# A change to a kernel

A Trainium2 kernel in raw Bass for eight cores. Each change is traced through the code before it is run; then its result is given, and at the end why.

## The inputs

From the reference program:

~~~python
kernel_name = 'mk_vit_tower_d1_tok_img512_r4_0fbce1'
~~~

The reference program's inputs, by name, type and shape, before any split over the cores:

~~~text
x: float32 [16, 128, 60, 108]
L0_tok_W: float32 [128, 6272]
L0_tok_b: float32 [128]
L0_attn_qkv_w: float32 [384, 128]
L0_attn_qkv_b: float32 [384]
L0_attn_out_w: float32 [128, 128]
L0_attn_out_b: float32 [128]
L0_ffn_ln1_g: float32 [128]
L0_ffn_ln1_b: float32 [128]
L0_ffn_Wq: float32 [128, 128]
L0_ffn_bq: float32 [128]
L0_ffn_Wk: float32 [128, 128]
L0_ffn_bk: float32 [128]
L0_ffn_Wv: float32 [128, 128]
L0_ffn_bv: float32 [128]
L0_ffn_Wo: float32 [128, 128]
L0_ffn_bo: float32 [128]
L0_ffn_gate_W: float32 [128, 8]
L0_ffn_gate_b: float32 [8]
L0_ffn_W1: float32 [8, 128, 512]
L0_ffn_b1: float32 [8, 512]
L0_ffn_W2: float32 [8, 512, 128]
L0_ffn_b2: float32 [8, 128]
~~~

## The kernel

This version passes the check below. Parts that the changes do not touch are left out, as marked.

~~~python
from contextlib import ExitStack
import numpy as np
import concourse.bass as bass
from concourse import mybir
F32 = mybir.dt.float32
F32R = mybir.dt.float32r
BF16 = mybir.dt.bfloat16
I32 = mybir.dt.int32
ALU = mybir.AluOpType
ACT = mybir.ActivationFunctionType
AX = mybir.AxisListType
CORES = 8
B_ALL, C, HI, WI = 16, 128, 60, 108
B = B_ALL // CORES
KH, STRIDE, PAD = 7, 3, 3
HO, WO = (HI + 2 * PAD - KH) // STRIDE + 1, (WI + 2 * PAD - KH) // STRIDE + 1
TAPS = KH * KH
L = HO * WO
HL = L // 2
H, HD = 8, C // 8
KB = 120
NB = L // KB
HB = NB // 2
GH = 4
NG = H // GH
# ... lines 26 to 35 stand in the diff
EPS = 1e-5
SCALE = 1.0 / float(HD) ** 0.5
SLOTS = KB
TILES = (L + E * (SLOTS - 1)) // SLOTS
GROUPS = ((0, 4), (4, 3), (7, 3), (10, 3))
assert GROUPS[-1][0] + GROUPS[-1][1] == TILES
GW = GROUPS[0][1] * SLOTS
# ... lines 43 to 47 left out
CHUNKS = (((0, 11), (11, 10), (21, 10)), ((27, 11), (38, 11), (49, 11)))
FIRST_ROW = (-PAD, STRIDE * HROWS - PAD)
CH = len(CHUNKS[0])
# ... lines 51 to 62 stand in the diff
MAX0_AT, MAX0_TAPS = 52, 38
ROWS_AFTER = 6
def unit(u):
    return u // NG % B, u // (NG * B), u % NG
# ... lines 67 to 92 stand in the diff
            step, _, hf = name.partition(".")
# ... lines 94 to 96 left out
        at = (u - 2 * n) * STEPS + s
        if -STEPS <= at < 4 * STEPS:
            yield i, l, at
def unit_stacked(u):
    return ((1, 0), (0, 1), (1, 1))[u // 2]
def chain_no(i, l):
    return l * B + i
# ... lines 104 to 118 left out
DVE_AT = (
# ... lines 120 to 125 left out
    {"add.0": (-3, 1), "centre.0": (-1, 1), "add.1": (2, 1), "centre.1": (3, 0), "split.0": (5, 1),
     "split.1": (6, 0), "choose": (8, 1), "place": (9, 1), "assign": (10, 0), "into.0": (10, 1),
# ... lines 128 to 137 stand in the diff
     "moved.2": (19, 1), "moved.3": (20, 1)},
    {"inverse.0": (-1, 1), "tokens.0": (2, 0), "inverse.1": (4, 1), "tokens.1": (5, 1), "exp": (8, 1),
     "moved.0": (11, 0), "load.0": (11, 1), "slots.0": (11, 1), "slots.1": (12, 0), "load.1": (12, 1),
     "load.2": (14, 1), "load.3": (14, 1), "moved.1": (15, 1), "moved.2": (19, 1), "moved.3": (22, 0),
# ... lines 142 to 151 stand in the diff
PICK_AT = 8
# ... lines 153 to 160 left out
def beside(table, u, s, place):
    for i, l, at in chains(u, s):
        for name, where in table[l + (l == ATT and i == B - 1)].items():
            if where == (at, place):
# ... lines 165 to 185 stand in the diff
        for half in range(2):
            use(f"conv{i}.{half}", "CV")
    for t in range(2 * TAPS):
        for step, n in first_chain(t):
# ... lines 190 to 199 stand in the diff
                use(name)
    for u in range(UNITS):
        for qh in range(2):
# ... lines 203 to 205 left out
    for u in range(UNITS + 4):
        for s in range(STEPS):
            for place in range(2):
                for step, n, i, l in beside(PE_AT, u, s, place):
# ... lines 210 to 216 stand in the diff
    return table
USES = slot_uses()
def slot(name):
    return USES[name][0]
def filled(name):
# ... lines 222 to 229 stand in the diff
    "q1": [C, C], "k1": [C, C], "v1": [C, C], "bv1": [KB, C], "o0": [C, NG, C], "o1": [C, NG, C],
    "gate_w": [C, E], "gate_b": [KB, NB, E], "key": [KB, NB, E], "b1": [C, E * FB], "b2": [1, E * C],
    "ones": [C, C], "earlier": [KB, KB], "steps": [KB, E, NB], "first": [KB, E, E], "last": [1, E, E],
# ... lines 233 to 239 stand in the diff
    with ExitStack() as ctx:
        def sb(name, shape, dt=F32):
            return ctx.enter_context(nc.sbuf_tensor(name, shape, dt))
        def psum(name, shape):
            return ctx.enter_context(nc.psum_tensor(name, shape, F32))
        def sem(name):
            return ctx.enter_context(nc.semaphore(name))
        def halves(ap):
# ... lines 248 to 268 stand in the diff
        expert = [sb(f"expert{i}", [1, TILES], I32) for i in range(B)]
# ... lines 270 to 277 stand in the diff
        row_parts = sb("row_parts", [KB, 2, NB, C], F32R)
        with ExitStack() as early:
            def sb_conv(name, shape, dt=F32):
                return early.enter_context(nc.sbuf_tensor(name, shape, dt, side="right"))
# ... lines 282 to 284 left out
            x_parts = sb_conv("x_parts", [C, 2, 2, XSIZE], F32R)
# ... lines 286 to 298 stand in the diff
        P = [halves(t[0:KB, :]) for t in P_all]
        w2_tile = [t[:, 0:FF].rearrange("p (f n) -> p f n", f=FB) for t in P_all[0:2]]
# ... lines 301 to 310 left out
        def raw_and_parts(m, hf, c):
            row0, rows = CHUNKS[hf][c]
# ... lines 313 to 327 stand in the diff
        w_high, w_split = sem("w_high"), sem("w_split")
        consts_loaded, late_loaded, cleared = sem("consts_loaded"), sem("late_loaded"), sem("cleared")
        raw_in = [sem(f"raw_in{n}") for n in range(len(raw_buffers))]
        x_high, x_split = sem("x_high"), sem("x_split")
        full = {s: sem(f"{s}_full") for s in BANKS}
# ... lines 333 to 342 stand in the diff
        gate_step, gate_exp = sem("gate_step"), sem("gate_exp")
        rows_high, rows_split = sem("rows_high"), sem("rows_split")
        w1_picked, w2_picked = sem("w1_picked"), sem("w2_picked")
        into_ready, back_ready, moved_back = sem("into_ready"), sem("back_ready"), sem("moved_back")
        out_high, out_split = sem("out_high"), sem("out_split")
        weighted_out, y_ready, stored = sem("weighted_out"), sem("y_ready"), sem("stored")
# ... lines 349 to 367 stand in the diff
            def load_rows(m, hf, c):
                row0, rows = CHUNKS[hf][c]
                n = (m * 2 + hf) * CH + c
                if n > 2:
                    sp.wait_ge(x_split, n - 1)
# ... lines 373 to 379 left out
            def load_late(experts):
                for e in experts:
                    sp.dma_start(w1[:, e, :], consts["w1"][:, e, :]).then_inc(late_loaded, 16)
                    sp.dma_start(w2[:, FB * e:FB * (e + 1), :], consts["w2"][:, FB * e:FB * (e + 1), :]).then_inc(late_loaded, 16)
# ... lines 384 to 389 left out
            for name in LOADS:
                sp.dma_start(K[name][:], consts[name]).then_inc(consts_loaded, 16)
            for m, hf in ((0, 1), (1, 0), (1, 1)):
# ... lines 393 to 401 stand in the diff
                sp.dma_start(out[i], y[i][:]).then_inc(stored, 16)
            sp.wait_ge(stored, B * 16)
        @block.tensor
        def _(pe):
            def mm(out_ap, lhsT, rhs, start=True, stop=True, **kw):
                return nc.tensor.matmul(out_ap, lhsT, rhs, start=start, stop=stop, skip_group_check=True, **kw)
            def free(use):
                pe.wait_ge(read[slot(use)], before(use))
# ... lines 410 to 451 left out
            def out_half(l, i, hf):
# ... lines 453 to 457 left out
                for g in range(NG):
                    last = mm(half(use), K[f"o{a}"][:, g, :], on[g][:, cols(hf)], start=(g == 0), stop=(g == NG - 1))
# ... lines 460 to 509 stand in the diff
                pe.wait_ge(tok_ready, i * 2 + hf + 1)
                free(use)
# ... lines 512 to 560 left out
            def down(i, t):
# ... lines 562 to 570 left out
                last.then_inc(full[slot(use)], 1)
            def bring_back(i, t):
                n = i * TILES + t
                pe.wait_ge(out_split, n + 1)
# ... lines 575 to 581 stand in the diff
                                  start=(t == 0 and part == 0), stop=(t == TILES - 1 and part == 1))
                last.then_inc(moved_back, 1)
            pe.wait_ge(cleared, CLEARED)
# ... lines 585 to 588 left out
            for t in range(2 * TAPS):
                conv_tap(1, t // TAPS, t % TAPS)
                for step, hf in first_chain(t):
# ... lines 592 to 595 left out
                    else:
# ... lines 597 to 606 stand in the diff
                        out_half(l, i, n)
                    elif step == "mean":
# ... lines 609 to 619 left out
                    elif step in ("slots", "weights"):
# ... lines 621 to 648 stand in the diff
                        stage(*tile_at(g - lag))
# ... lines 650 to 652 left out
        def _(act):
# ... lines 654 to 667 left out
            def evacuate(i, name, hf):
# ... lines 669 to 671 left out
                nc.scalar.activation(qk[:, z, cols(hf)], half(use), ACT.Identity, bias=vec(f"{name}1")).then_inc(read[slot(use)], 1)
            def high(i, a, hf):
                c = chain_no(i, a)
                if a == 0:
                    act.wait_ge(rope_ready, (2 * i + hf + 1) * 2)
# ... lines 677 to 703 stand in the diff
                k = u * 2 + qh
# ... lines 705 to 707 left out
                nc.scalar.activation(sums[:], sums[:], ACT.Exp, scale=-1.0).then_inc(inverse_ready, 1)
# ... lines 709 to 749 left out
            nc.scalar.activation(minus[:], K["ident"][0:KB, 0:KB], ACT.Copy, scale=-1.0).then_inc(minus_ready, 1)
            evac_conv(0, 0)
            evac_conv(0, 1)
            for hf in range(2):
# ... lines 754 to 767 stand in the diff
                for t in group_tiles(g):
                    picked[i, t] = nc.scalar.value_load(expert[i][:, t:t + 1], min_val=0, max_val=E - 1)
            def chain_steps(u, s, place):
                for step, n, i, l in beside(ACT_AT, u, s, place):
                    if step == "inverse":
                        inverse_deviation(l, i, n)
                    elif step in PIECES:
# ... lines 775 to 782 stand in the diff
                        gate_exps(i)
# ... lines 784 to 789 left out
                    elif step == "load":
# ... lines 791 to 818 stand in the diff
                    hidden(*tile_at(g))
# ... lines 820 to 824 left out
        def _(dve):
# ... lines 826 to 853 left out
            def turn(i, name, hf):
# ... lines 855 to 866 left out
                if turned:
                    for part in (name[0], name):
                        use = f"{part}0.{i}.{hf}"
                        dve.wait_ge(read[slot(use)], filled(use))
                    nc.vector.tensor_tensor(qk[:, z, cols(hf)], xc[:, cols(hf)], sq[:, cols(hf)], ALU.add).then_inc(rope_ready, 1)
# ... lines 872 to 878 stand in the diff
                                        K[f"bv{l}"][:, :].rearrange("p (h d) -> p h d", d=HD).unsqueeze(1).to_broadcast([KB, HB, H, HD]),
# ... lines 880 to 897 stand in the diff
                hold(dve)
                nc.vector.stream_shuffle(sums[:], o_sb[:], [HD + r % HD for r in range(32)]).then_inc(sums_ready, 1)
# ... lines 900 to 952 left out
                nc.vector.tensor_tensor(share, tiles.unsqueeze(1).to_broadcast([KB, E, E]), K["first"][:], ALU.mult).then_inc(gate_step, 1)
# ... lines 954 to 968 left out
                nc.vector.tensor_tensor(share[0:1], tiles[0:1].unsqueeze(1).to_broadcast([1, E, E]), K["last"][:], ALU.mult).then_inc(gate_step, 1)
# ... lines 970 to 988 left out
            def into_slots(i, g):
# ... lines 990 to 992 left out
                    dve.wait_ge(full["CV"], filled(use))
# ... lines 994 to 1001 stand in the diff
                if t == 0:
                    dve.wait_ge(read["CV"], filled(f"slots.1.{i}"))
                if n >= 3:
                    dve.wait_ge(moved_back, n - 2)
                nc.vector.tensor_scalar(back[n % 3][:], slot_line[i], K["slot_no"][:, t:t + 1], None, ALU.is_equal).then_inc(back_ready, 1)
# ... lines 1007 to 1049 left out
            def chain_steps(u, s, place):
                for step, n, i, l in beside(DVE_AT, u, s, place):
# ... lines 1052 to 1068 left out
                        assign_tiles(i)
                    elif step == "diagonal":
# ... lines 1071 to 1088 stand in the diff
                if tile_at(g):
# ... lines 1090 to 1098 left out
        def _(pool):
            for hf in range(2):
                for part in range(2):
                    t = x_part(hf, part).bitcast(F32)
                    pad, inner = ((slice(0, PAD), slice(PAD, XROWS)), (slice(XROWS - 1, XROWS), slice(0, XROWS - 1)))[hf]
                    nc.gpsimd.memset(t[:, pad, :, :], 0.0).then_inc(cleared, 1)
# ... lines 1105 to 1145 stand in the diff
                if p >= 0:
                    pool.wait_ge(full["CV"], filled(f"out{p // B + 1}.{p % B}.{qh}"))
                hold(pool)
                nc.gpsimd.tensor_tensor(on[u % NG][:, cols(qh)], o_sb[:], sums[:], ALU.mult).then_inc(on_ready, 1)
# ... lines 1150 to 1153 left out
            ones(0)
# ... lines 1155 to 1164 stand in the diff
            def chain_steps(u, s):
                for where in range(2):
# ... lines 1167 to 1174 stand in the diff
                n = i * TILES + t
# ... lines 1176 to 1179 left out
                if n >= 2:
                    use = f"up{(n - 2) // TILES}.{(n - 2) % TILES}"
                    pool.wait_ge(full[slot(use)], filled(use))
                    hold(pool)
# ... lines 1184 to 1191 stand in the diff
                    if s == NB + 2:
# ... lines 1193 to 1207 left out
def layouts(p):
# ... lines 1209 to 1218 left out
    def rows(v):
        return np.broadcast_to(v, (KB, C))
    def const(shape, values):
        return np.broadcast_to(np.asarray(values, np.float32), shape)
# ... lines 1223 to 1228 left out
    consts = {
# ... lines 1230 to 1240 left out
        "ones": const((C, C), 1.0), "earlier": np.triu(np.ones((KB, KB), np.float32), 1),
# ... lines 1242 to 1248 stand in the diff
def kernel(**inputs):
# ... lines 1250 to 1263 left out
~~~

## The check

Each version is built for the chip and then run in the instruction-level simulator with its race detector on. The run must end, and the outputs must be finite and agree with the reference within bounds. A version can fail by a data race, a semaphore race, a deadlock, NaN or inf, wrong values, a read of memory that it has not written, or a refusal by the build. The simulator fills memory that was never written with NaN and refuses most reads of bytes that still belong to an earlier tile. The race detector takes semaphore waits and drains, with what follows from them, as order. Queue order serves between TensorE's matmuls and transposes, except in the row-tile case below; on another engine it does not order a compute instruction's write after an earlier compute instruction's read, whatever the distance. It also counts as data races, when nothing orders them, two engines on one PSUM bank and 32-partition quadrant, reads included; two matmuls from different row tiles of one tiling mode into one bank and quadrant; and two Pool instructions in which different Q7 cores both read or both write the same 16 partitions, the cores being counted from each operand's start partition. A wait on an engine's compute instruction covers its earlier compute instructions. Most reads of SBUF or PSUM bytes last written under another tensor's name are refused, padding included.

## Change 1, to the kernel above

~~~diff
--- before.py
+++ after.py
@@ -26,10 +26,9 @@
 ATT = 2
 UNITS = ATT * B * NG
 STEPS = 2 * NB
-PAIRS = GH * NB
-MAXIMA = 2 * PAIRS
-HEAD_MAXIMA = 2 * NB
-RING = 6
+GP = GH // 2
+MAXIMA = GP * NB * 2
+RING = 3
 NP = 4
 E, FF = 8, 4 * C
 FB = FF // C
@@ -51,12 +50,14 @@
 RAW_ROWS = 11
 W_CHUNKS = ((0, 8), (8, 16), (16, 24), (24, 32), (32, 40), (40, TAPS))
 BIG_TAPS = 40
-TERMS = ((0, 0), (0, 1), (1, 0), (1, 1), (0, 2), (2, 0))
-FIRST_LOW = 4
+TERMS = ((0, 0), (0, 1), (1, 0))
 SROWS = HD * len(TERMS)
-MAXROW = C - 3
-STACK_IN = 16 * len(TERMS)
-PART_STEPS = 5
+MAX_PARTS = 2
+TROWS = C // 2
+KROWS = SROWS + MAX_PARTS
+STACK_IN = 2 * 16 * len(TERMS)
+ROWS_IN = 16 * GH
+PIECE = HL // 2
 PIECES = ("q", "qp", "k", "kp", "v")
 FIRST_AT = {"mean.0": 4, "mean.1": 5, "var.0": 11, "var.1": 12} | {
     f"{name}.{hf}": 18 + len(PIECES) * hf + n for hf in range(2) for n, name in enumerate(PIECES)}
@@ -67,26 +68,24 @@
 def first_max(t):
     lo, hi = (min(max(0, at - MAX0_AT), MAX0_TAPS) for at in (t, t + 1))
     return range(lo * MAXIMA // MAX0_TAPS, hi * MAXIMA // MAX0_TAPS)
-AHEAD = (0, 0, 0, 0, 0, 0, 2, 0)
-MAX_STEPS = ((0, 10), (1, 9))
-def first_heads(t):
-    ready = {j: next(tap for tap in range(2 * TAPS) if HEAD_MAXIMA * (j + 1) - 1 in first_max(tap)) + ROWS_AFTER for j in range(GH)}
-    return [j for j in range(GH) if min(ready[j], 2 * TAPS) == t]
+ROWS0_AT = MAX0_AT + MAX0_TAPS + ROWS_AFTER
+EVEN_STEPS, ODD_STEPS, ROWS_LAG = (0, 9), (9, 19), 1
+def max_steps(v):
+    if v == 1:
+        return 0, 9
+    start, end = ODD_STEPS if v % 2 else EVEN_STEPS
+    base = (v - 1 - v % 2) * STEPS
+    return base + start, base + end
 def next_max(u, s):
-    if u + 1 >= UNITS:
-        return range(0), range(0)
-    start, steps = MAX_STEPS[u % 2]
-    n = MAXIMA - AHEAD[u]
-    lo, hi = min(max(s - start, 0), steps), min(max(s + 1 - start, 0), steps)
-    return range(AHEAD[u] if s == 0 else 0), range(AHEAD[u] + lo * n // steps, AHEAD[u] + hi * n // steps)
-def heads_of(*maxima):
-    return [n // HEAD_MAXIMA for some in maxima for n in some if n % HEAD_MAXIMA == HEAD_MAXIMA - 1]
-def heads_in(u, s):
-    if s == 0 and u == 0:
-        return 0, range(0)
-    if s == 0:
-        return u, heads_of(*next_max(u - 1, STEPS - 1))
-    return u + 1, heads_of(*next_max(u, s - 1))
+    at, found = u * STEPS + s, []
+    for v in range(1, UNITS):
+        start, end = max_steps(v)
+        if start <= at < end:
+            lo, hi = ((at + d - start) * MAXIMA // (end - start) for d in range(2))
+            found += [(v, n) for n in range(lo, hi)]
+    return found
+def rows_at(u, s):
+    return [v for v in range(1, UNITS) if max_steps(v)[1] - 1 + ROWS_LAG == u * STEPS + s]
 def first_chain(t):
     for name, at in FIRST_AT.items():
         if at == t:
@@ -128,10 +127,9 @@
      "diagonal.0": (11, 0), "into.1": (13, 0), "into.2": (15, 1), "into.3": (19, 0), "diagonal.1": (23, 0)},
 )
 ACT_AT = (
-    {"inverse.0": (2, 0), "inverse.1": (3, 0), "high.0": (5, 1), "middle.0": (7, 0), "high.1": (8, 1),
-     "middle.1": (9, 1)},
-    {"inverse.0": (0, 0), "q.0": (1, 0), "k.0": (2, 0), "high.0": (2, 1), "middle.0": (4, 0),
-     "inverse.1": (5, 0), "q.1": (7, 0), "k.1": (8, 0), "high.1": (8, 1), "middle.1": (9, 0)},
+    {"inverse.0": (2, 0), "inverse.1": (3, 0), "high.0": (5, 1), "high.1": (8, 1)},
+    {"inverse.0": (0, 0), "q.0": (1, 0), "k.0": (2, 0), "high.0": (2, 1),
+     "inverse.1": (5, 0), "q.1": (7, 0), "k.1": (8, 0), "high.1": (8, 1)},
     {"inverse.0": (0, 0), "tokens.0": (3, 1), "inverse.1": (5, 0), "tokens.1": (6, 0), "exp": (10, 1),
      "slots.0": (14, 0), "load.0": (14, 1), "slots.1": (15, 0), "load.1": (15, 1), "weights.0": (16, 0),
      "load.2": (16, 1), "weights.1": (17, 0), "load.3": (17, 1), "moved.0": (18, 0), "moved.1": (19, 0),
@@ -142,10 +140,8 @@
      "weights.0": (24, 0), "weights.1": (25, 1)},
 )
 POOL_AT = (
-    {"normalise.0": (2, 1), "normalise.1": (3, 0), "rest.0": (6, 0), "low.0": (7, 0), "rest.1": (8, 1),
-     "low.1": (9, 1)},
-    {"normalise.0": (0, 0), "rest.0": (2, 1), "low.0": (4, 0), "normalise.1": (5, 1), "rest.1": (8, 1),
-     "low.1": (9, 1)},
+    {"normalise.0": (2, 1), "normalise.1": (3, 0), "low.0": (6, 0), "low.1": (8, 1)},
+    {"normalise.0": (0, 0), "low.0": (2, 1), "normalise.1": (5, 1), "low.1": (8, 1)},
     {"normalise.0": (0, 1), "normalise.1": (5, 1)},
     {"normalise.0": (-1, 1), "normalise.1": (5, 1)},
 )
@@ -165,21 +161,18 @@
                 step, _, number = name.partition(".")
                 yield step, int(number or 0), i, l
 GATE_STEPS, HOT_STEP, SLOT_STEP, EXPERT_STEP, SPREAD_STEP = 22, 6, 15, 20, 21
-def row_uses(u, heads):
-    return [f"rows{u}.{j}.{hf}" for j in heads for hf in range(2)]
 def step_uses(u, s):
-    ahead, more = ([f"max{u + 1}.{n}" for n in some] for some in next_max(u, s))
-    rows = row_uses(*heads_in(u, s))
-    order = ahead + (rows if s == 0 else [])
-    for j in range(GH):
-        order += [f"s{u}.{s}.{j}"] + more[j:j + 1]
-    return order + more[GH:] + (rows if s else [])
+    some = [f"max{v}.{n}" for v, n in next_max(u, s)]
+    order = []
+    for pp in range(GP):
+        order += [f"s{u}.{s}.{pp}"] + some[pp:pp + 1]
+    return order + some[GP:] + [f"rows{v}" for v in rows_at(u, s)]
 def slot_uses():
     table, used, ring = {}, {}, 0
     def use(name, at=None):
         nonlocal ring
         if at is None:
-            at, ring = f"T{ring % RING}", ring + 1
+            at, ring = f"D{ring % RING}", ring + 1
         table[name] = (at, used.get(at, 0))
         used[at] = used.get(at, 0) + 1
     for i in range(B):
@@ -190,10 +183,8 @@
             use(f"{step}0.0.{n}")
         for n in first_max(t):
             use(f"max0.{n}")
-        for name in row_uses(0, first_heads(t)):
-            use(name)
-    for name in row_uses(0, first_heads(2 * TAPS)):
-        use(name)
+        if t == ROWS0_AT:
+            use("rows0")
     for u in range(UNITS):
         for s in range(STEPS):
             for name in step_uses(u, s):
@@ -210,7 +201,6 @@
                     use(names.get(step, step + "{l}.{i}.{n}").format(n=n, i=i, l=l), "CV")
     for i in range(B):
         use(f"acc{i}", "T4")
-        table.setdefault("ring_end", ("T5", used["T5"]))
         for t in range(TILES):
             use(f"up{i}.{t}", f"T{t % 2}")
             use(f"down{i}.{t}", f"T{2 + t % 2}")
@@ -222,8 +212,10 @@
     return USES[name][1] + 1
 def before(name):
     return USES[name][1]
-def pair_no(u, s, pair):
-    return (u * STEPS + s) * 2 + pair
+def pair_no(u, s, pp):
+    return (u * STEPS + s) * GP + pp
+def unit_pairs(g):
+    return range(GP * g, GP * (g + 1))
 LOADS = {
     "vecs": [C, 12], "mean_w": [C, C], "q0": [C, C], "qp0": [C, C], "k0": [C, C], "kp0": [C, C], "v0": [C, C],
     "cos": [C, L], "sin": [C, L], "bv0": [KB, C], "ident": [C, C],
@@ -233,7 +225,7 @@
     "tile_no": [1, TILES, E], "slot_no": [KB, TILES],
 }
 LATE_EXPERTS = (range(0, 3), range(3, 6), range(6, E))
-LATE = {"w1": [C, E, FF], "w2": [C, E * FB, C], "iota": [KB, TILES * SLOTS]}
+LATE = {"w1": [C, E, FF], "w2": [C, E * FB, C], "iota": [KB, GW]}
 VEC = {n: k for k, n in enumerate(
     ["conv_b", "q0", "qp0", "k0", "kp0", "q1", "k1", "o0", "o1", "ln_g", "ln_b", "eps"])}
 def build(nc, x, w_conv, consts, out):
@@ -248,21 +240,24 @@
             return ap.rearrange("p (a b) -> p a b", a=2)
         def cols(hf):
             return slice(hf * HL, (hf + 1) * HL)
-        ring = psum("ring", [128, RING, 512])
-        BANKS = {f"T{n}": ring[:, n:n + 1, :] for n in range(RING)}
+        ring = psum("ring", [128, 2 * RING, 512])
+        BANKS = {f"D{n}": ring[:, 2 * n:2 * n + 2, :] for n in range(RING)}
+        BANKS |= {f"T{n}": ring[:, n:n + 1, :] for n in range(2 * RING)}
         BANKS |= {"O": psum("O", [128, 1, 512]), "CV": psum("CV", [128, 1, 512])}
         results = ring[:, 4:6, 0:HL]
         def bank(use):
             return BANKS[slot(use)][:, 0, :]
         def half(use):
             return BANKS[slot(use)][:, 0, 0:HL]
+        def both(use):
+            return BANKS[slot(use)][:, :, 0:HL]
         K = {name: sb(name, shape) for name, shape in LOADS.items()}
         qk = sb("qk", [C, 2, L])
         hc = [sb(f"hc{i}", [C, L]) for i in range(B)]
         nx = [sb(f"nx{i}", [C, L]) for i in range(B)]
         xc, sq = sb("xc", [C, L]), sb("sq", [C, L])
-        rm = [sb(f"rm{n}", [KB, PAIRS, 2]) for n in range(2)]
-        rmp, minus = sb("rmp", [KB, PAIRS, C - SROWS], BF16), sb("minus", [KB, KB], BF16)
+        rm = [sb(f"rm{n}", [KB, GH, NB, 2]) for n in range(2)]
+        rmp, minus = sb("rmp", [KB, NB, GH, MAX_PARTS], F32R), sb("minus", [KB, KB], F32R)
         gt, gs = sb("gt", [KB, 6, NB, E]), sb("gs", [KB, 6, NB])
         gx, tiles_of = sb("gx", [KB, 2, E * E]), sb("tiles_of", [KB, 3, E])
         ends, chosen = sb("ends", [1, TILES, E]), sb("chosen", [1, TILES])
@@ -270,8 +265,12 @@
         with ExitStack() as early:
             def sb_early(name, shape, dt=F32):
                 return early.enter_context(nc.sbuf_tensor(name, shape, dt))
-            big = sb_early("big", [C, 2 * H * L], BF16)
-            parts = sb_early("parts", [C, 6, L], BF16)
+            w_staged = sb_early("w_staged", [C, BIG_TAPS * C])
+        with ExitStack() as early:
+            def sb_early(name, shape, dt=F32):
+                return early.enter_context(nc.sbuf_tensor(name, shape, dt))
+            big = sb_early("big", [C, H // 2, 2, L], F32R)
+            parts = sb_early("parts", [C, 4, L], F32R)
             v_first = sb_early("v_first", [KB, NB * H * 32])
         into = [sb(f"into{n}", [KB, NB, GW], F32R) for n in range(2)]
         back = [sb(f"back{n}", [SLOTS, L], F32R) for n in range(3)]
@@ -286,13 +285,14 @@
         def sb_late(name, shape, dt=F32):
             return ctx.enter_context(nc.sbuf_tensor(name, shape, dt, side="right"))
         w1, w2 = sb_late("w1", [C, E, FF]), sb_late("w2", [C, E * FB, C])
-        stack_second = sb_late("stack_second", [C, 2 * H * L], BF16)
+        stack_second = sb_late("stack_second", [C, H // 2, 2, L], F32R)
+        max_line = sb_late("max_line", [GH * MAX_PARTS, L], F32R)
         P_all = [sb_late(f"P{n}", [C, 2 * HL]) for n in range(NP)]
         v_second = sb_late("v_second", [KB, NB * H * 32])
         on = [sb_late(f"on{g}", [C, L]) for g in range(NG)]
         o_sb, sums = sb_late("o_sb", [C, HL]), sb_late("sums", [C, HL])
         h1, tok = ([sb_late(f"{name}{i}", [C, L]) for i in range(B)] for name in ("h1", "tok"))
-        iota = sb_late("iota", [KB, TILES * SLOTS])
+        iota = sb_late("iota", [KB, GW])
         sorted_tok = [sb_late(f"sorted_tok{i}", [C, TILES * SLOTS]) for i in range(B)]
         w1_tile, b2_tile = sb_late("w1_tile", [C, 2, FF]), sb_late("b2_tile", [1, 2, C])
         moved = [sb_late(f"moved{n}", [SLOTS, 2, C], F32R) for n in range(2)]
@@ -313,15 +313,14 @@
             n, r = (m * 2 + hf) * CH + c, row0 - FIRST_ROW[hf]
             src = raw_buffers[raw_use(n)[0]][:, 0:rows, :].rearrange("p r (w s) -> p r s w", s=STRIDE)
             return src, *(x_part(hf, part)[:, r:r + rows, :, 1:1 + WI // STRIDE] for part in range(2))
-        stack = [t[:, :].rearrange("p (s h n) -> p s h n", h=H, s=2) for t in (big, stack_second)]
+        stack = [big, stack_second]
         V = [t[:, :].rearrange("p (b h d) -> p b h d", h=H, d=32) for t in (v_first, v_second)]
-        bigf = big[:, :].bitcast(F32)
-        w_raw = [bigf[:, 0:BIG_TAPS * C], qk[:, :, :].rearrange("p a b -> p (a b)")[:, 0:(TAPS - BIG_TAPS) * C]]
+        w_raw = [w_staged[:, :], qk[:, :, :].rearrange("p a b -> p (a b)")[:, 0:(TAPS - BIG_TAPS) * C]]
         diagonal, slot_line = qk[0:KB, 0, :], [qk[0:KB, 1, :], nx[0][0:KB, :]]
         weight_line = [K["cos"], K["sin"]]
         y = hc
         def part_of(n, hf):
-            return parts[:, n:n + 4:3, cols(hf)]
+            return parts[:, n:n + 3:2, cols(hf)]
         def vec(name):
             return K["vecs"][:, VEC[name]:VEC[name] + 1]
         w_in = [sem(f"w_in{c}") for c in range(len(W_CHUNKS))]
@@ -333,10 +332,11 @@
         read = {s: sem(f"{s}_read") for s in BANKS}
         sq_ready, log_ready, rstd_ready, n_ready = sem("sq_ready"), sem("log_ready"), sem("rstd_ready"), sem("n_ready")
         rope_ready = sem("rope_ready")
-        high_ready, rest_ready, mid_ready, low_ready = (sem(f"{n}_ready") for n in ("high", "rest", "mid", "low"))
+        high_ready, low_ready = sem("high_ready"), sem("low_ready")
         ones_ready = sem("ones_ready")
-        stacked = [sem(f"stacked{h}") for h in range(H)]
+        stacked = [sem(f"stacked{p}") for p in range(H // 2)]
         maxima_ready, rowmax_part, minus_ready = sem("maxima_ready"), sem("rowmax_part"), sem("minus_ready")
+        rows_in = sem("rows_in")
         pv_done = sem("pv_done")
         sums_ready, sums_log, inverse_ready, on_ready = sem("sums_ready"), sem("sums_log"), sem("inverse_ready"), sem("on_ready")
         tok_ready = sem("tok_ready")
@@ -349,19 +349,27 @@
         held = {nc.vector.engine: sem("held_vector"), nc.gpsimd.engine: sem("held_gpsimd")}
         ALL_CONSTS = 16 * len(LOADS)
         X_CLEARED = 3 * 2 * 2
-        CLEARED = X_CLEARED + 2
+        CLEARED = X_CLEARED + 1
         LATE_LOADED = 16 * (2 * E + 1)
         def hold(eng):
             eng.sem_inc(held[eng.engine], 1)
         def stack_heads(sp, i, a):
-            c = chain_no(i, a)
-            sp.wait_ge(mid_ready, 2 * (c + 1))
+            if a == 0:
+                sp.wait_ge(ones_ready, i + 1)
+            sp.wait_ge(low_ready, 2 * (chain_no(i, a) + 1))
             for h in range(H):
+                p, row = h // 2, TROWS * (h % 2)
                 for r, (qp, kp) in enumerate(TERMS):
-                    if h == 0 and r == FIRST_LOW:
-                        sp.wait_ge(low_ready, 2 * (c + 1))
-                    sp.dma_start(stack[i][HD * r:HD * (r + 1), :, h, :],
-                                 parts[HD * h:HD * (h + 1), qp:4 + kp:3 + kp - qp, :]).then_inc(stacked[h], 16)
+                    sp.dma_start(stack[i][row + HD * r:row + HD * (r + 1), p, :, :].bitcast(F32),
+                                 parts[HD * h:HD * (h + 1), qp:3 + kp:2 + kp - qp, :].bitcast(F32)).then_inc(stacked[p], 16)
+        def stack_maxima(sp, u):
+            i, a, g = unit(u)
+            use = f"rows{u}"
+            sp.wait_ge(read[slot(use)], filled(use))
+            for j in range(GH):
+                row = TROWS * (j % 2) + SROWS
+                sp.dma_start(stack[i][row:row + MAX_PARTS, GP * g + j // 2, 0, :].bitcast(F32),
+                             max_line[MAX_PARTS * j:MAX_PARTS * (j + 1), :].bitcast(F32)).then_inc(rows_in, 16)
         block = ctx.enter_context(nc.Block())
         @block.sync
         def _(sp):
@@ -393,9 +401,12 @@
                 for c in range(CH):
                     load_rows(m, hf, c)
             stack_heads(sp, 0, 0)
-            for u in range(0, UNITS - 2, 2):
-                stack_heads(sp, *unit_stacked(u))
-                load_late(LATE_EXPERTS[u // 2])
+            for u in range(0, UNITS, 2):
+                stack_maxima(sp, u)
+                stack_maxima(sp, u + 1)
+                if u < UNITS - 2:
+                    stack_heads(sp, *unit_stacked(u))
+                    load_late(LATE_EXPERTS[u // 2])
             sp.dma_start(iota[:], consts["iota"]).then_inc(late_loaded, 16)
             for i in range(B):
                 sp.wait_ge(y_ready, i + 1)
@@ -460,50 +471,53 @@
                 last.then_inc(full["CV"], 1)
             def maxima(u, n):
                 i, a, g = unit(u)
-                pair, hf = divmod(n, 2)
-                h, qb = GH * g + pair // NB, pair % NB
-                use = f"max{u}.{n}"
-                if n % HEAD_MAXIMA == 0:
-                    pe.wait_ge(stacked[h], (chain_no(i, a) + 1) * STACK_IN)
-                free(use)
-                mm(half(use)[0:KB, :], stack[i][0:SROWS, 0, h, qb * KB:(qb + 1) * KB],
-                   stack[i][0:SROWS, 1, h, cols(hf)]).then_inc(full[slot(use)], 1)
-            def max_rows(u, j):
-                if (u, j) == (0, 0):
+                pp, qb, hf = n // (2 * NB), n // 2 % NB, n % 2
+                p, use = GP * g + pp, f"max{u}.{n}"
+                if n % (2 * NB) == 0:
+                    pe.wait_ge(stacked[p], (chain_no(i, a) + 1) * STACK_IN)
+                free(use)
+                for r in range(2):
+                    rows = slice(TROWS * r, TROWS * r + SROWS)
+                    last = mm(both(use)[0:KB, r, :], stack[i][rows, p, 0, qb * KB:(qb + 1) * KB],
+                              stack[i][rows, p, 1, cols(hf)], tile_position=(TROWS * r, 0))
+                last.then_inc(full[slot(use)], 1)
+            def max_rows(u):
+                if u == 0:
                     pe.wait_ge(minus_ready, 1)
-                pe.wait_ge(rowmax_part, (u * GH + j + 1) * PART_STEPS)
-                for hf in range(2):
-                    use = f"rows{u}.{j}.{hf}"
-                    free(use)
-                    for b in range(HB):
-                        last = mm(bank(use)[SROWS:C, b * KB:(b + 1) * KB], rmp[:, j * NB + HB * hf + b, :], minus[:],
-                                  tile_position=(0, SROWS))
-                    last.then_inc(full[slot(use)], 1)
-            def scores(u, s, j):
+                pe.wait_ge(rowmax_part, (u + 1) * MAX_PARTS)
+                use = f"rows{u}"
+                free(use)
+                for b in range(NB):
+                    last = mm(both(use)[0:GH * MAX_PARTS, b // HB, b % HB * KB:(b % HB + 1) * KB],
+                              rmp[:, b, :, :].rearrange("p j n -> p (j n)"), minus[:])
+                last.then_inc(full[slot(use)], 1)
+            def scores(u, s, pp):
                 i, a, g = unit(u)
                 qh, kb = divmod(s, NB)
-                use, h = f"s{u}.{s}.{j}", GH * g + j
-                if s == 0:
-                    pe.wait_ge(ones_ready, i + 1)
-                    for name in row_uses(u, [j]):
-                        pe.wait_ge(read[slot(name)], filled(name))
-                free(use)
-                mm(half(use)[0:KB, :], stack[i][:, 1, h, kb * KB:(kb + 1) * KB],
-                   stack[i][:, 0, h, cols(qh)]).then_inc(full[slot(use)], 1)
-            def weighted(u, s):
+                use, p = f"s{u}.{s}.{pp}", GP * g + pp
+                if s == 0 and pp == 0:
+                    pe.wait_ge(rows_in, (u + 1) * ROWS_IN)
+                free(use)
+                for r in range(2):
+                    rows = slice(TROWS * r, TROWS * r + KROWS)
+                    last = mm(both(use)[0:KB, r, :], stack[i][rows, p, 1, kb * KB:(kb + 1) * KB],
+                              stack[i][rows, p, 0, cols(qh)], tile_position=(TROWS * r, 0))
+                last.then_inc(full[slot(use)], 1)
+            def weighted(u, s, piece):
                 i, a, g = unit(u)
                 qh, kb = divmod(s, NB)
                 use = f"o{u}.{qh}"
-                if kb == 0:
+                if kb == 0 and piece == 0:
                     free(use)
+                for pp in range(GP) if piece == 0 else ():
+                    prob = f"s{u}.{s}.{pp}"
+                    pe.wait_ge(read[slot(prob)], filled(prob))
+                at = slice(PIECE * piece, PIECE * (piece + 1))
                 for j in range(GH):
-                    prob = f"s{u}.{s}.{j}"
-                    pe.wait_ge(read[slot(prob)], filled(prob))
-                for j in range(GH):
-                    last = mm(BANKS["O"][32 * j:32 * (j + 1), 0, 0:HL], V[i][:, kb, GH * g + j, :],
-                              P[pair_no(u, s, j // 2) % NP][:, j % 2, :], start=(kb == 0), stop=(kb == NB - 1),
+                    last = mm(BANKS["O"][32 * j:32 * (j + 1), 0, at], V[i][:, kb, GH * g + j, :],
+                              P[pair_no(u, s, j // 2) % NP][:, j % 2, at], start=(kb == 0 and piece == 0), stop=(kb == NB - 1),
                               tile_position=(0, 32 * j))
-                    if j % 2:
+                    if j % 2 and piece == 1:
                         last.then_inc(pv_done, 1)
             def token_rows(i, hf):
                 use = f"tokens.{hf}.{i}"
@@ -575,7 +589,6 @@
                 pe.wait_ge(back_ready, n + 1)
                 if t == 0:
                     free(f"acc{i}")
-                    free("ring_end")
                 for hf in range(2):
                     for part in range(2):
                         last = mm(results[:, hf, :], moved[n % 2][:, part, :], back[n % 3][:, cols(hf)],
@@ -597,10 +610,8 @@
                         project(0, 0, step, hf)
                 for n in first_max(t):
                     maxima(0, n)
-                for j in first_heads(t):
-                    max_rows(0, j)
-            for j in first_heads(2 * TAPS):
-                max_rows(0, j)
+                if t == ROWS0_AT:
+                    max_rows(0)
             def chain_steps(u, s, place):
                 for step, n, i, l in beside(PE_AT, u, s, place):
                     if step == "out":
@@ -621,28 +632,26 @@
                         line(i, step, n, SPREAD_STEP if step == "slots" else SPREAD_STEP + 1)
                     elif step == "move":
                         move(i, n)
+            def before_step(u, s, piece):
+                if (u, s) != (0, 0):
+                    weighted(*((u, s - 1) if s else (u - 1, STEPS - 1)), piece)
             for u in range(UNITS):
                 for s in range(STEPS):
-                    ahead, more = next_max(u, s)
-                    of, heads = heads_in(u, s)
-                    for n in ahead:
-                        maxima(u + 1, n)
-                    for j in heads if s == 0 else ():
-                        max_rows(of, j)
-                    for j in range(GH):
-                        scores(u, s, j)
-                        for n in more[j:j + 1]:
-                            maxima(u + 1, n)
-                        if j == 1:
+                    some = next_max(u, s)
+                    for pp in range(GP):
+                        scores(u, s, pp)
+                        for v, n in some[pp:pp + 1]:
+                            maxima(v, n)
+                        before_step(u, s, pp)
+                        if pp == 0:
                             chain_steps(u, s, 0)
-                    if (u, s) != (0, 0):
-                        weighted(*((u, s - 1) if s else (u - 1, STEPS - 1)))
-                    for n in more[GH:]:
-                        maxima(u + 1, n)
-                    for j in heads if s else ():
-                        max_rows(of, j)
+                    for v, n in some[GP:]:
+                        maxima(v, n)
+                    for v in rows_at(u, s):
+                        max_rows(v)
                     chain_steps(u, s, 1)
-            weighted(UNITS - 1, STEPS - 1)
+            for piece in range(2):
+                weighted(UNITS - 1, STEPS - 1, piece)
             for g in range(TAIL_STEPS + TILES + 2):
                 for lag, stage in enumerate((up, down, bring_back)):
                     if tile_at(g - lag):
@@ -677,27 +686,23 @@
                 else:
                     use = f"k1.{i}.{hf}"
                     act.wait_ge(read[slot(use)], filled(use))
-                for h in range(H) if hf == 0 else ():
-                    act.wait_ge(stacked[h], c * STACK_IN)
+                for p in range(H // 2) if hf == 0 else ():
+                    act.wait_ge(stacked[p], c * STACK_IN)
                 nc.scalar.activation(part_of(0, hf), qk[:, :, cols(hf)], ACT.Copy).then_inc(high_ready, 1)
-            def middle(i, a, hf):
-                act.wait_ge(rest_ready, 2 * chain_no(i, a) + hf + 1)
-                nc.scalar.activation(part_of(1, hf), qk[:, :, cols(hf)], ACT.Copy).then_inc(mid_ready, 1)
-            def rows(u, j):
-                i, a, g = unit(u)
-                for hf, use in enumerate(row_uses(u, [j])):
-                    act.wait_ge(full[slot(use)], filled(use))
-                    nc.scalar.activation(stack[i][SROWS:C, 0, GH * g + j, cols(hf)], half(use)[SROWS:C, :],
-                                         ACT.Copy).then_inc(read[slot(use)], 1)
-            def exps(u, s, j):
-                n, use = pair_no(u, s, j // 2), f"s{u}.{s}.{j}"
-                if n >= NP and j % 2 == 0:
+            def rows(u):
+                use = f"rows{u}"
+                act.wait_ge(rows_in, u * ROWS_IN)
+                act.wait_ge(full[slot(use)], filled(use))
+                nc.scalar.activation(halves(max_line[:, :]), both(use)[0:GH * MAX_PARTS], ACT.Copy).then_inc(read[slot(use)], 1)
+            def exps(u, s, pp):
+                n, use = pair_no(u, s, pp), f"s{u}.{s}.{pp}"
+                if n >= NP:
                     act.wait_ge(pv_done, n - (NP - 1))
                 act.wait_ge(full[slot(use)], filled(use))
-                nc.scalar.activation(P[n % NP][:, j % 2, :], half(use)[0:KB, :], ACT.Exp, scale=SCALE).then_inc(read[slot(use)], 1)
+                nc.scalar.activation(P[n % NP], both(use)[0:KB], ACT.Exp, scale=SCALE).then_inc(read[slot(use)], 1)
             def evac_out(u, qh):
                 k = u * 2 + qh
-                act.wait_ge(pv_done, (k + 1) * 2 * NB)
+                act.wait_ge(pv_done, (k + 1) * GP * NB)
                 act.wait_ge(on_ready, k)
                 nc.scalar.activation(o_sb[:], half(f"o{u}.{qh}"), ACT.Copy).then_inc(read["O"], 1)
             def invert_sums(u, qh):
@@ -754,14 +759,9 @@
                 inverse_deviation(0, 0, hf)
             for hf in range(2):
                 high(0, 0, hf)
-                middle(0, 0, hf)
             evac_conv(1, 0)
-            for t in range(2 * TAPS):
-                for j in first_heads(t):
-                    rows(0, j)
+            rows(0)
             evac_conv(1, 1)
-            for j in first_heads(2 * TAPS):
-                rows(0, j)
             picked = {}
             def load(i, g):
                 act.wait_ge(gate_step, i * GATE_STEPS + EXPERT_STEP)
@@ -775,8 +775,6 @@
                         evacuate(i, step, n)
                     elif step == "high":
                         high(i, l, n)
-                    elif step == "middle":
-                        middle(i, l, n)
                     elif step == "tokens":
                         tokens(i, n)
                     elif step == "exp":
@@ -791,28 +789,23 @@
                         load(i, n)
             for u in range(UNITS):
                 for s in range(STEPS):
-                    of, heads = heads_in(u, s)
-                    for j in heads if s == 0 else ():
-                        rows(of, j)
                     exps(u, s, 0)
-                    exps(u, s, 1)
                     if u and s == 1:
                         invert_sums(u - 1, 1)
                     if s == NB + 2:
                         invert_sums(u, 0)
                     chain_steps(u, s, 0)
-                    exps(u, s, 2)
-                    exps(u, s, 3)
+                    exps(u, s, 1)
                     if u and s == 0:
                         evac_out(u - 1, 1)
                     if s == NB:
                         evac_out(u, 0)
-                    for j in heads if s else ():
-                        rows(of, j)
+                    for v in rows_at(u, s):
+                        rows(v)
                     chain_steps(u, s, 1)
             evac_out(UNITS - 1, 1)
             invert_sums(UNITS - 1, 1)
-            act.wait_ge(pv_done, 2 * UNITS * STEPS)
+            act.wait_ge(pv_done, GP * UNITS * STEPS)
             pick_second(0, 0)
             for g in range(TAIL_STEPS + TILES):
                 if tile_at(g):
@@ -872,7 +865,7 @@
             def values(l, i, hf):
                 use = f"v{l}.{i}.{hf}"
                 if l:
-                    dve.wait_ge(pv_done, (i * NG + NG) * 2 * STEPS)
+                    dve.wait_ge(pv_done, (i * NG + NG) * GP * STEPS)
                 dve.wait_ge(full[slot(use)], filled(use))
                 nc.vector.tensor_tensor(V[i][:, HB * hf:HB * (hf + 1), :, 0:HD],
                                         bank(use)[0:KB, 0:HB * C].rearrange("p (b h d) -> p b h d", h=H, d=HD),
@@ -880,18 +873,18 @@
                                         ALU.add).then_inc(read[slot(use)], 1)
             def reduce_rows(u, n):
                 use = f"max{u}.{n}"
+                pp, qb, hf = n // (2 * NB), n // 2 % NB, n % 2
                 if n == 0 and u >= 2:
-                    dve.wait_ge(rowmax_part, (u - 1) * GH * PART_STEPS)
+                    dve.wait_ge(rowmax_part, (u - 1) * MAX_PARTS)
                 dve.wait_ge(full[slot(use)], filled(use))
-                nc.vector.tensor_reduce(rm[u % 2][:, n // 2, n % 2:n % 2 + 1], half(use)[0:KB, :], AX.X,
+                nc.vector.tensor_reduce(rm[u % 2][:, 2 * pp:2 * pp + 2, qb, hf:hf + 1], both(use)[0:KB], AX.X,
                                         ALU.max).then_inc(read[slot(use)], 1)
-                if n % HEAD_MAXIMA == HEAD_MAXIMA - 1:
-                    for m in range(n + 1 - HEAD_MAXIMA, n + 1):
+                if n == MAXIMA - 1:
+                    for m in range(MAXIMA):
                         use = f"max{u}.{m}"
-                        if m + RING > n:
+                        if all(slot(f"max{u}.{k}") != slot(use) for k in range(m + 1, MAXIMA)):
                             dve.wait_ge(read[slot(use)], filled(use))
-                    pairs = slice(n // HEAD_MAXIMA * NB, (n // HEAD_MAXIMA + 1) * NB)
-                    whole, other = (rm[u % 2][:, pairs, hf] for hf in range(2))
+                    whole, other = (rm[u % 2][:, :, :, hf] for hf in range(2))
                     nc.vector.tensor_tensor(whole, whole, other, ALU.max).then_inc(maxima_ready, 1)
             def spread_sums(u, qh):
                 dve.wait_ge(read["O"], filled(f"o{u}.{qh}"))
@@ -994,8 +987,8 @@
                 if n == 0:
                     dve.wait_ge(late_loaded, LATE_LOADED)
                 for b in range(NB):
-                    last = nc.vector.tensor_scalar(into[g % 2][:, b, 0:tiles * SLOTS], iota[:, t0 * SLOTS:(t0 + tiles) * SLOTS],
-                                                   gs[:, 4, b:b + 1], None, ALU.is_equal)
+                    last = nc.vector.tensor_scalar(into[g % 2][:, b, 0:tiles * SLOTS], iota[:, 0:tiles * SLOTS],
+                                                   gs[:, 4, b:b + 1], float(-t0 * SLOTS), ALU.subtract, ALU.is_equal)
                 last.then_inc(into_ready, 1)
             def back_from(i, t):
                 n = i * TILES + t
@@ -1071,18 +1064,16 @@
                         spread(i, n)
             for u in range(UNITS):
                 for s in range(STEPS):
-                    ahead, more = next_max(u, s)
-                    for n in ahead:
-                        reduce_rows(u + 1, n)
-                    for n in more[:2]:
-                        reduce_rows(u + 1, n)
+                    some = next_max(u, s)
+                    for v, n in some[:1]:
+                        reduce_rows(v, n)
                     if u and s == 1:
                         spread_sums(u - 1, 1)
                     if s == NB + 1:
                         spread_sums(u, 0)
                     chain_steps(u, s, 0)
-                    for n in more[2:]:
-                        reduce_rows(u + 1, n)
+                    for v, n in some[1:]:
+                        reduce_rows(v, n)
                     chain_steps(u, s, 1)
             spread_sums(UNITS - 1, 1)
             for g in range(TAIL_STEPS + TILES + 1):
@@ -1105,41 +1096,30 @@
                     nc.gpsimd.memset(t[:, inner, :, 0:1], 0.0).then_inc(cleared, 1)
                     nc.gpsimd.memset(t[:, inner, :, XCOLS - 1:XCOLS], 0.0).then_inc(cleared, 1)
             nc.gpsimd.memset(v_first[:], 1.0).then_inc(cleared, 1)
-            nc.gpsimd.memset(rmp[:], 0.0).then_inc(cleared, 1)
             def ones(i):
-                nc.gpsimd.memset(stack[i][SROWS:C, 1, :, :], 1.0).then_inc(ones_ready, 1)
-                pool.wait_ge(ones_ready, i + 1)
+                for row in (TROWS // 2, TROWS + TROWS // 2):
+                    last = nc.gpsimd.memset(stack[i][row:row + TROWS // 2, :, 1, :], 1.0)
+                last.then_inc(ones_ready, 1)
+            def row_max_parts(u):
+                pool.wait_ge(maxima_ready, u + 1)
+                if u:
+                    use = f"rows{u - 1}"
+                    pool.wait_ge(full[slot(use)], filled(use))
                 hold(pool)
-            def row_max_parts(u, j):
-                base = (u * GH + j) * PART_STEPS
-                pool.wait_ge(maxima_ready, u * GH + j + 1)
-                if u:
-                    for use in row_uses(u - 1, [j]):
-                        pool.wait_ge(full[slot(use)], filled(use))
+                whole = rm[u % 2][:, :, :, 0].rearrange("p j b -> p b j")
+                first, rest = (rmp[:, :, :, n] for n in range(MAX_PARTS))
+                nc.gpsimd.tensor_copy(first, whole).then_inc(rowmax_part, 1)
+                pool.wait_ge(rowmax_part, u * MAX_PARTS + 1)
                 hold(pool)
-                pairs = slice(j * NB, (j + 1) * NB)
-                whole = rm[u % 2][:, pairs, 0]
-                for n in range(3):
-                    part = rmp[:, pairs, MAXROW - SROWS + n]
-                    nc.gpsimd.tensor_copy(part, whole).then_inc(rowmax_part, 1)
-                    pool.wait_ge(rowmax_part, base + 2 * n + 1)
-                    hold(pool)
-                    if n < 2:
-                        nc.gpsimd.tensor_tensor(whole, whole, part, ALU.subtract).then_inc(rowmax_part, 1)
-                        pool.wait_ge(rowmax_part, base + 2 * n + 2)
-                        hold(pool)
+                nc.gpsimd.tensor_tensor(rest, whole, first.bitcast(F32), ALU.subtract).then_inc(rowmax_part, 1)
             def normalise(l, i, hf):
                 pool.wait_ge(rstd_ready, chain_no(i, l) * 2 + hf + 1)
                 hold(pool)
                 nc.gpsimd.tensor_tensor(nx[i][:, cols(hf)], xc[:, cols(hf)], sq[:, cols(hf)], ALU.mult).then_inc(n_ready, 1)
-            def rest(i, a, hf):
+            def low(i, a, hf):
                 pool.wait_ge(high_ready, 2 * chain_no(i, a) + hf + 1)
                 hold(pool)
-                nc.gpsimd.tensor_tensor(qk[:, :, cols(hf)], qk[:, :, cols(hf)], part_of(0, hf), ALU.subtract).then_inc(rest_ready, 1)
-            def low(i, a, hf):
-                pool.wait_ge(mid_ready, 2 * chain_no(i, a) + hf + 1)
-                hold(pool)
-                nc.gpsimd.tensor_tensor(part_of(2, hf), qk[:, :, cols(hf)], part_of(1, hf), ALU.subtract).then_inc(low_ready, 1)
+                nc.gpsimd.tensor_tensor(part_of(1, hf), qk[:, :, cols(hf)], part_of(0, hf).bitcast(F32), ALU.subtract).then_inc(low_ready, 1)
             def scale_out(u, qh):
                 k, p = u * 2 + qh, u // NG - 1
                 pool.wait_ge(inverse_ready, k + 1)
@@ -1155,10 +1135,8 @@
             normalise(0, 0, 0)
             normalise(0, 0, 1)
             for hf in range(2):
-                rest(0, 0, hf)
                 low(0, 0, hf)
-            for j in range(GH):
-                row_max_parts(0, j)
+            row_max_parts(0)
             pool.wait_ge(full["CV"], filled("conv1.1"))
             hold(pool)
             nc.gpsimd.memset(v_second[:], 1.0).then_inc(cleared, 1)
@@ -1167,8 +1145,6 @@
                     for step, n, i, l in beside(POOL_AT, u, s, where):
                         if step == "normalise":
                             normalise(l, i, n)
-                        elif step == "rest":
-                            rest(i, l, n)
                         elif step == "low":
                             low(i, l, n)
             def pick_weights(i, t):
@@ -1184,8 +1160,9 @@
                 nc.gpsimd.tensor_copy(w1_tile[:, n % 2:n % 2 + 1, :], w1[:, bass.ds(picked, 1), :]).then_inc(w1_picked, 1)
             for u in range(UNITS):
                 for s in range(STEPS):
-                    for j in heads_of(*next_max(u, s)):
-                        row_max_parts(u + 1, j)
+                    for v, n in next_max(u, s):
+                        if n == MAXIMA - 1:
+                            row_max_parts(v)
                     chain_steps(u, s)
                     if u and s == 1:
                         scale_out(u - 1, 1)
@@ -1242,7 +1219,7 @@
         "steps": const((KB, E, NB), SLOTS * np.arange(NB)), "first": const((KB, E, E), SLOTS * (e[None, :] < e[:, None])),
         "last": const((1, E, E), e[None, :] <= e[:, None]), "tile_no": const((1, TILES, E), np.arange(TILES)[:, None]),
         "slot_no": const((KB, TILES), np.arange(TILES)[None, :] * SLOTS + np.arange(KB)[:, None]),
-        "iota": const((KB, TILES * SLOTS), np.arange(TILES * SLOTS)),
+        "iota": const((KB, GW), np.arange(GW)),
     }
     w_conv = p["L0_tok_W"].reshape(C, C, TAPS).transpose(1, 2, 0)
     return w_conv, consts
~~~

### Trace

1. Hunks in order.
- Constants: `PAIRS`, `HEAD_MAXIMA` go; `GP`, `RING = 3`, three `TERMS`, `TROWS`, `KROWS`, `STACK_IN`, `ROWS_IN`, `PIECE` come.
- Schedule: `max_steps`, `next_max`, `rows_at` replace the head-wise functions; `middle` and `rest` leave the tables.
- `slot_uses`: ring slots `D0..D2` (two banks each); `T` slots remain for the tail; `ring_end` goes.
- SBUF: `rm`, `rmp`, `minus`, `w_staged`, `big`, `parts`, `stack_second`, new `max_line`, shorter `iota`.
- Semaphores: `rest_ready`, `mid_ready` go; `rows_in` comes; `stacked` per head pair; `CLEARED` one less.
- SP: `stack_heads` rewritten, `stack_maxima` added.
- PE: row-tiled `maxima` and `scores`, one `max_rows` per unit, `weighted` in two column pieces.
- ACT, DVE, Pool follow; `into_slots` subtracts a group base.

2. Sizes. HO=20, WO=36, L=720, HL=360, KB=120, NB=6, STEPS=12, UNITS=8, GP=2, MAXIMA=24, SROWS=48, KROWS=50, TILES=13, GW=480. PSUM: 6 ring banks plus `O` and `CV` give 8. One score output is 360 fp32, 1440 bytes, inside one bank.

3. Do the two row tiles of a pair collide in PSUM? `both(use)[0:KB, r, :]` puts tile (0,0) into bank 2n and tile (64,0) into bank 2n+1. Reuse of a slot passes `free(use)`, and the evacuation behind it waited for the last matmul. PE matmuls complete in program order, as the Trainium skill's tensor-engine page states, so the increment on `r=1` covers `r=0`. Different banks close this.

4. Slot order. `step_uses` gives s.0, first maximum, s.1, second maximum, the rest, rows. PE issues `scores(u,s,0)`, `some[0:1]`, `scores(u,s,1)`, `some[1:2]`, `some[GP:]`, `max_rows`: equal. In the prologue `ROWS0_AT` = 52+38+6 = 96, below 98, so `rows0` is issued. Windows: v=1 steps 0–9, v=2 12–21, v=3 21–31, v=4 36–45, v=7 69–79. They do not overlap; rows come at 9, 21, 31, 45 and so on, before units 1, 2, 3, 4 need them at 12, 24, 36, 48.

5. Probability buffers. `pv_done` rises twice per step, on `j % 2 and piece == 1`. `exps` for pair n waits n-3. At step k pair 0 it needs 2k-3, pair 1 needs 2k-2; weighted(k-2) reaches 2k-2 and is issued beside scores(k-1). No cycle. `evac_out` waits (k+1)*12, six steps of two: right.

6. Does splitting `weighted` break accumulation? `start=(kb == 0 and piece == 0)`: piece 0 clears the bits of the bank in quadrant j. The Trainium skill's PSUM page says that a matmul without the flag overwrites where the bit is clear, so piece 1 at kb=0 overwrites columns 180–359, then adds. Each j has its own quadrant. Correct.

7. D to T at the tail: `up0.0` has `before` 0, so `free` waits for nothing. Does ACT still read banks 0–5? The final `weighted` at piece 0 waits for reads of both s7.11 pairs; ACT's earlier exps precede them, and every earlier DVE read was met by a later `free` of its slot. This also carries the removed `ring_end` wait.

8. Indices. `parts[qp:3+kp:2+kp-qp]`: (0,0) gives 0,2; (0,1) gives 0,3; (1,0) gives 1,2. `part_of(1)` is 1:4:2, planes 1,3. `rmp` flattened as `(j n)` gives row 2j+n, and `stack_maxima` takes rows 2j..2j+1 to partition 48 or 112 of pair `GP*g+j//2`. Scores read rows 0–49 and 64–113. Key rows 48, 49, 112, 113 come from memsets over 32–63 and 96–127. These overlap term rows 32–47 and 96–111, so the order matters: `stack_heads` waits `ones_ready` at a=0, and layer 1 rewrites terms only.

9. `max_line` reuse: `rows(u)` waits `rows_in` u*64, all four 16-count DMAs of every earlier unit. `scores` waits (u+1)*64. Full totals only, so no partial count is trusted. SP order: maxima 0, 1, heads (1,0), maxima 2, 3, heads (0,1). Heads (1,0) follow rows1 at step 9 and are needed at step 12; heads (0,1) follow step 31 and are needed at 36. No cycle.

10. Pool and DVE. `rowmax_part` gains 2 per unit; `max_rows` waits (u+1)*2 and DVE reuse of `rm` at u waits (u-1)*2, unit u-2's two reads. Pool waits `full` of the previous rows before rewriting `rmp`. `CLEARED` is 12+1, matching the single `v_first` memset. The DVE merge waits on the last maximum of each of the slots used. The `into` comparison tests iota-(-base), since `float(-t0 * SLOTS)` is subtracted: iota + t0*120, the same integers as before, exact.

11. Operand kinds. DMAs bitcast both sides to F32, so no cast on SP. GpSimd touches no PSUM. One memset writes `stack` as F32R directly, while x-part memsets bitcast; the Trainium skill does not say whether that dtype is refused.

12. Space on the left: constants 20804, through `expert` about 47376. `big` 23040 + `parts` 11520 + `v_first` 6144 ends at 88080, whereas `into`, `back`, `row_parts` end at 85200. Before, both sums were 37824. So `v_first` hangs 2880 bytes past the later left pointer. Listed late right tensors total 118080: 88080+118080 = 206160, below about 208 KiB. Conv tensors: `x_parts` is about 62016; the other conv lines and `raw_buffers` are left out, so whether they reach below 88080 cannot be formed. This stays open.

13. `max_line` lies 55808–58688 bytes from the right end, and `rows(0)` may write it before conv's last tap. What shared those bytes depends on the same omitted lines. ACT waits on `full` of rows0, after tap 96 on PE, so only a tensor read by tap 97 would be exposed.

14. `w_staged` under `big`: weights are written and read as `w_staged`; `big` is filled by memset and DMA in all rows that are read. The wait before `ones(0)` is omitted, and was already needed when `ones` wrote rows 96–127 over the staging.

15. Forecast: counts, slots, banks and indices agree throughout. The riskiest new access is the row-tiled pair write, closed by `both(use)[0:KB, r, :]`. The overhang of `v_first` and the early write of `max_line` are possible faults on unseen allocations only, so a pass is the likelier outcome, with real doubt.

Verdict before the run: it passes the check (chance of passing: 60 in 100).

### Result

The version was refused by the build.

~~~text
AssertionError: memset: ap has dtype dt.float32r, which MEMSET cannot write (the compiler back end fails NEFF generation with NCC_IXCG864, an ISA check); memset a float32 bitcast of the access pattern instead, ap.bitcast(dt.float32), which fills it with the constant's float32 bits (a float32r matmul truncates the low 12 mantissa bits of whatever the tile holds)
  line 1238, in kernel: build(nc, ap["x"], ap["w_conv"], {k: ap[f"c_{k}"] for k in (*LOADS, *LATE)}, out)
  line 1089, in build: @block.gpsimd
  line 1134, in _: ones(0)
  line 1101, in ones: last = nc.gpsimd.memset(stack[i][row:row + TROWS // 2, :, 1, :], 1.0)
~~~

## Trying a fix

Step 11 found it: `ones` memsets `stack` as F32R. The message names that line (1101), called from `ones(0)` at 1134. `big` and `stack_second`, BF16 before, are now F32R. The output needs `.bitcast(F32)`, as on the `x_part` memsets; the float32r tensor stays for the matmuls.

~~~diff
--- before.py
+++ after.py
@@ -1099,5 +1099,5 @@
             def ones(i):
                 for row in (TROWS // 2, TROWS + TROWS // 2):
-                    last = nc.gpsimd.memset(stack[i][row:row + TROWS // 2, :, 1, :], 1.0)
+                    last = nc.gpsimd.memset(stack[i][row:row + TROWS // 2, :, 1, :].bitcast(F32), 1.0)
                 last.then_inc(ones_ready, 1)
             def row_max_parts(u):
~~~

The one line serves both `ones(0)` and `ones(1)`, and 1.0 has no low mantissa bits to lose. Bytes, counts and order stay the same; the other printed memsets write F32. The refusal came before any simulated run, so an overlap of `v_first` or `max_line` with conv tensors, or a race, may still be hidden. A pass is somewhat likelier than not. Chance of passing: 66 in 100.

The patched version failed with a data race.

~~~text
RaceCondition: Serialization hazard (Pool instruction with Q7 core 0 writing SBUF partitions 32-47 then Pool instruction with Q7 core 2 writing SBUF partitions 32-47): the earlier instruction is Pool instruction #18 and engine Pool is only synchronized with Pool instructions through #17 when the current instruction issues; two Q7 cores both reading, or both writing, the same 16 SBUF partitions at the same time can corrupt data and hang the Pool engine (seen on trn2 hardware). Make the Pool engine wait for the earlier instruction's completion before it issues the current one.
Earlier instruction:
I-7457 :  PL Memset out=[dt.float32@big_set+185040:[[5760, 32], [1440, 4], [1, 720]]] mode=Const constant=1065353216 
Current instruction:
[cut]
~~~

### A second try, on top of the first

The first fault is gone: the float32 memset was built and ran, so a second fault shows. Offset 185040 is 32 × 5760 + 720, plane 1 from partition 32: the first memset of `ones(0)`, Pool #18, where core 0 writes partitions 32-47. The current instruction is cut; likely it is `normalise(0, 0, 0)`, which starts at partition 0, so core 2 writes 32-47. The change removed the `ones_ready` wait and `hold` after the memset. Restoring them guards only what follows; `row_max_parts` also lost its closing wait, and the place of `ones(1)` is left out. One memset from partition 0 keeps the mapping equal on both sides. The extra rows are term rows, which `stack_heads` fills only after `ones_ready` at `a == 0`.

~~~diff
--- before.py
+++ after.py
@@ -1098,7 +1098,5 @@
             nc.gpsimd.memset(v_first[:], 1.0).then_inc(cleared, 1)
             def ones(i):
-                for row in (TROWS // 2, TROWS + TROWS // 2):
-                    last = nc.gpsimd.memset(stack[i][row:row + TROWS // 2, :, 1, :].bitcast(F32), 1.0)
-                last.then_inc(ones_ready, 1)
+                nc.gpsimd.memset(stack[i][:, :, 1, :].bitcast(F32), 1.0).then_inc(ones_ready, 1)
             def row_max_parts(u):
                 pool.wait_ge(maxima_ready, u + 1)
~~~

All Pool instructions printed here now start at partition 0, so core k serves the same 16 partitions in each and the hazard cannot arise before or after `ones`. `ones_ready` still rises once per sequence. The new risk is the extra rows, whose earlier aliased readers should be covered by the same omitted waits. An early write of `max_line`, the overhang of `v_first`, or another race later in the run may still appear. Chance of passing: 72 in 100.

The patched version passed the check.

The run confirms that the version with both patches passes; it was not run on a chip. Together the two patches cure both faults and add no wait. The second gives up the narrow memset: partitions 0-31 and 64-95 of plane 1 are written too. "Step 11 found it" claims too much: that step left the refusal open. "should be covered by the same omitted waits" guesses at left-out lines; `normalise(0, 0, 0)` was an inference that no run named.

## Why change 1 failed

Two rules decide the case. The build's message gives the first: a memset cannot write a `float32r` pattern; the cure it names is to memset a float32 bitcast of the operand instead. Before the change the stacks were BF16, which that rule does not touch.

The check gives the second: two Pool instructions in which different Q7 cores both write, or both read, the same 16 partitions need a wait or an explicit drain between them, and queue order is not enough. Cores are counted from the operand's start partition. The old `ones` also started away from partition 0, at `SROWS`, which was 96, but its closing wait and `hold` ordered it before what followed. The new one kept a nonzero start and dropped them. With one start partition for all Pool instructions of this kernel, each core meets only its own partitions, and no wait is needed for this rule.

On a chip. The build refuses this version, so no program exists and nothing reaches a chip.

The trace in hindsight. Step 11 met the first fault and left it open. The printed kernel gave the hint: `x_parts` is F32R, and its clearing code takes `x_part(hf, part).bitcast(F32)` before every memset, while `v_first`, a plain F32 tensor, is memset without one. An unexplained difference between an old and a new memset on the same dtype should have lowered the chance well below 60.

No step took up the second fault. Step 8 gave the new partition ranges, 32–63 and 96–127, and step 10 counted Pool's semaphores, but neither set those starts beside the removed wait or asked which core serves which partitions.

Step 15 named the row-tiled pair write as the riskiest access and left the memsets out of the weighing. The overhang of `v_first` and the early write of `max_line`, in steps 12 and 13, stayed open; the patched version keeps both allocations and passed, so neither is a fault the check sees. Step 10 misread the `into` comparison: `ALU.subtract` takes `gs[:, 4, b:b + 1]` from `iota`, and `float(-t0 * SLOTS)` is the value that `ALU.is_equal` compares with, not one that is subtracted; the test still holds for the same integers, so its conclusion stands.

To carry over. When a change retypes a buffer to `float32r`, check each memset of it for a `.bitcast(F32)`: the build refuses a bare one. When a Pool instruction starts away from partition 0, or loses the wait after it, compare its start partition with those of the Pool instructions before and after it. Where different cores would both write, or both read, the same 16 partitions, look for a wait or an explicit drain between the two.
